# A change to a kernel

A Trainium2 kernel in raw Bass. Each change is traced through the code before it is run; then its result is given, and at the end why.

## The inputs

From the reference program:

~~~python
kernel_name = 'mk_adj_preln_d1_adj_r2_308707'
_drawn_inputs = setup_inputs
def setup_inputs(seed: int=0):
    np.random.seed(seed)
    _w = jnp.asarray
    def _rec_inputs():
        import jax
        import jax.numpy as jnp
        _gk = jax.random.key(seed)
        x = -0.0005146 + 1 * jax.random.normal(jax.random.fold_in(_gk, 1), (8, 1024, 128), jnp.float32)
        _a = jax.random.bernoulli(jax.random.fold_in(_gk, 2), 0.00195312, (8, 1024, 1024))
        _a = jnp.logical_or(_a, jnp.swapaxes(_a, -1, -2))
        _a = jnp.logical_or(_a, jnp.eye(1024, dtype=bool))
        adj = _a.astype(jnp.int32)
        return (x, adj)
    x, adj = _rec_inputs()
    def _L0_gnn_setup():
        import jax, jax.numpy as jnp
        import numpy as np
        B, N, C, OUT, S = (4, 1024, 128, 128, 25)
        DENSITY = 0.008
        key = jax.random.key(seed)
        kA, kX, kW = jax.random.split(key, 3)
        A = jax.random.bernoulli(kA, DENSITY, (B, N, N)).astype(jnp.int32)
        X = jax.random.normal(kX, (B, N, C), dtype=jnp.float32)
        W = jax.random.normal(kW, (2 * C, OUT), dtype=jnp.float32) * np.float32(1.0 / np.sqrt(2 * C))
        b = jnp.zeros((OUT,), dtype=jnp.float32)
        return {'A': A, 'X': X, 'W': W, 'b': b}
    _L0_gnn_all = _L0_gnn_setup()
    _L0_gnn_in = {k: v for k, v in _L0_gnn_all.items() if k in ('W', 'b')}
    del _L0_gnn_all
    return {'x': x, 'adj': adj, 'L0_gnn_W': _L0_gnn_in['W'], 'L0_gnn_b': _L0_gnn_in['b']}
def setup_inputs(seed=0):
    import zlib
    import numpy as np
    out = dict(_drawn_inputs(seed))
    spreads = {'L0_gnn_b': (0.0, 0.1)}
    factors = {}
    for name, (base, spread) in spreads.items():
        noise = np.random.default_rng([zlib.crc32(name.encode()), seed]).standard_normal(out[name].shape)
        drawn = base * np.exp(spread * noise) if base else spread * noise
        out[name] = jnp.asarray(drawn.astype(out[name].dtype))
    for name, factor in factors.items():
        out[name] = (out[name] * factor).astype(out[name].dtype)
    return out
~~~

## The kernel

This version passes the check below.

~~~python
import concourse.bass as bass
from concourse import mybir
from contextlib import ExitStack
F32 = mybir.dt.float32
BF16 = mybir.dt.bfloat16
I32 = mybir.dt.int32
ALU = mybir.AluOpType
ACT = mybir.ActivationFunctionType
AX = mybir.AxisListType
P = 128
EPS = 1e-5
KEEP = 25
STATIC = 4
PAIR = 2
MARK = 128.0
CUT = -4096.0
SEL = 4
PARTS = 3
def gnn_layer(nc, x, adj, w, b, out):
    B, N, C = x.shape
    NQ = N // P
    NT = 4
    GN = NT * P
    HQ = NQ // 2
    G = B * N // GN
    NP = STATIC // PAIR
    XB = 8
    adj_g = adj.rearrange("b (g t p) m -> p (b g) t m", t=NT, p=P)
    x_g = x.rearrange("b (g t p) c -> p (b g) t c", t=NT, p=P)
    out_g = out.rearrange("b (g t p) c -> p (b g) t c", t=NT, p=P)
    ctx = ExitStack()
    with ctx:
        def sb(name, shape, dt):
            return ctx.enter_context(nc.sbuf_tensor(name, shape, dt))
        def pb(name, shape, dt):
            return ctx.enter_context(nc.psum_tensor(name, shape, dt))
        def sem(name):
            return ctx.enter_context(nc.semaphore(name))
        adj_i = sb("adj_i", [P, 2, NT, N], I32)
        adj_a = sb("adj_a", [P, 2, NT, N], BF16)
        maskT = sb("maskT", [P, 2, NQ, GN], BF16)
        rank = sb("rank", [P, 2, NQ, GN], BF16)
        pick = sb("pick", [P, 2, STATIC, HQ, GN], BF16)
        pick_more = sb("pick_more", [P, SEL, GN], BF16)
        xs = sb("xs", [P, XB, NT, C], F32)
        h32 = sb("h32", [P, 2, NT, C], F32)
        hpart = sb("hpart", [P, 2, NQ, PARTS, C], BF16)
        hrest = sb("hrest", [P, NT, C], F32)
        hT = sb("hT", [P, 2, GN], F32)
        acc = sb("acc", [P, NP, PAIR, GN], F32)
        agg = sb("agg", [P, 2, GN], F32)
        y = sb("y", [P, 2, NT, C], F32)
        stats = sb("stats", [P, NT, 6], F32)
        mv = sb("mv", [P, NT, 2], F32)
        std = sb("std", [P, NT], F32)
        rstd = sb("rstd", [P, NT], F32)
        nmr = sb("nmr", [P, NT], F32)
        eps_t = sb("eps_t", [P, 1], F32)
        w_t = sb("w_t", [P, 2, C], F32)
        b_t = sb("b_t", [1, C], F32)
        b_rest = sb("b_rest", [1, C], F32)
        b_row = sb("b_row", [1, PARTS, C], BF16)
        b_parts = sb("b_parts", [PARTS, C], BF16)
        id_b = sb("id_b", [P, P], BF16)
        id_f = sb("id_f", [P, P], F32)
        tri_rank = sb("tri_rank", [P, P], BF16)
        tri_cut = sb("tri_cut", [P, P], BF16)
        ones_b = sb("ones_b", [P, P], BF16)
        count_w = sb("count_w", [P, NQ, NQ + 1], BF16)
        level_neg = sb("level_neg", [P, P], F32)
        one_t = sb("one_t", [P, 1], F32)
        off_by = sb("off_by", [P, 2, GN], BF16)
        chunk_f = sb("chunk_f", [1, NQ], F32)
        most = sb("most", [NQ + 1, 1], F32)
        counts = sb("counts", [1, NQ + 1], F32)
        extra = sb("extra", [1, NQ], F32)
        some = sb("some", [1, NQ], F32)
        keys = sb("keys", [1, NQ], F32)
        KEYS, ACTIVE, LONG = 0, NQ, NQ + 1
        more = sb("more", [1, 2, 16], I32)
        got = [pb(f"got{n}", [P, PAIR, GN], F32) for n in range(NP)]
        got_more = pb("got_more", [P, GN], F32)
        flip = pb("flip", [P, GN], BF16)
        prefix = pb("prefix", [P, GN], F32)
        misc = pb("misc", [P, GN], F32)
        adj_in = [sem("adj_in0"), sem("adj_in1")]
        x_in = sem("x_in")
        w_in = sem("w_in")
        b_in = sem("b_in")
        zeroed = sem("zeroed")
        consts = sem("consts")
        b_split = sem("b_split")
        abs_done = sem("abs_done")
        flip_done = sem("flip_done")
        mask_done = sem("mask_done")
        prefix_done = sem("prefix_done")
        rank_done = sem("rank_done")
        pick_done = sem("pick_done")
        got_done = sem("got_done")
        max_done = sem("max_done")
        off_done = sem("off_done")
        sel_done = sem("sel_done")
        more_got = sem("more_got")
        more_max = sem("more_max")
        joined = sem("joined")
        agg_done = sem("agg_done")
        count_done = sem("count_done")
        most_done = sem("most_done")
        most_row = sem("most_row")
        counts_done = sem("counts_done")
        key_step = sem("key_step")
        more_done = sem("more_done")
        cut_prefix = sem("cut_prefix")
        cut_mask = sem("cut_mask")
        hT_psum = sem("hT_psum")
        hT_done = sem("hT_done")
        fin_done = sem("fin_done")
        y_done = sem("y_done")
        out_st = [sem("out_st0"), sem("out_st1")]
        ln = sem("ln")
        std_done = sem("std_done")
        h_done = sem("h_done")
        split_act = sem("split_act")
        split_pool = sem("split_pool")
        passed = sem("passed")
        LN_OPS = 2 * NT + 2
        KEY_OPS = 5
        CONSTS = 8
        block = ctx.enter_context(nc.Block())
        def wait(eng, s, v):
            if v > 0:
                eng.wait_ge(s, v)
        def wait_apart(eng, s, v):
            eng.wait_ge(s, v)
            eng.sem_inc(passed, 1)
        def further_items(eng, par, item):
            active = eng.value_load(more[0:1, par, ACTIVE:ACTIVE + 1], min_val=0, max_val=NQ)
            with eng.If(active):
                with eng.Fori(0, active) as t:
                    key = eng.value_load(more[0:1, par, bass.ds(t, 1)], min_val=0, max_val=NQ * (P - STATIC) + NQ - 1)
                    with eng.Fori(0, key // NQ) as level:
                        item(key % NQ, level)
                eng.nop()
        @block.sync
        def _(sp):
            def load_adj(g):
                wait(sp, abs_done, NT * (g - 1))
                sp.dma_start(adj_i[:, g % 2, :, :], adj_g[:, g, :, :]).then_inc(adj_in[g % 2], 16)
            def load_x(g):
                sp.wait_ge(x_in, 16 * (g - 3))
                wait(sp, y_done, g - XB + 1)
                sp.dma_start(xs[:, g % XB, :, :], x_g[:, g, :, :]).then_inc(x_in, 16)
            sp.dma_start(xs[:, 0:4, :, :], x_g[:, 0:4, :, :]).then_inc(x_in, 16)
            for g in (0, 1):
                load_adj(g)
            sp.dma_start(w_t[:, :, :], w.rearrange("(two p) o -> p two o", p=P)).then_inc(w_in, 16)
            sp.dma_start(b_t[0:1, :], b.rearrange("(one o) -> one o", one=1)).then_inc(w_in, 16)
            for g in (2, 3):
                load_adj(g)
            sp.wait_ge(b_split, 5)
            for n in range(PARTS):
                sp.dma_start(b_parts[n:n + 1, :], b_row[0:1, n, :]).then_inc(b_in, 16)
            for k in range(G):
                if k + 4 < G:
                    load_adj(k + 4)
                    load_x(k + 4)
                sp.wait_ge(y_done, k + 1)
                sp.dma_start(out_g[:, k, :, :], y[:, k % 2, :, :]).then_inc(out_st[k % 2], 16)
            for par in (0, 1):
                sp.wait_ge(out_st[par], 8 * G)
        @block.gpsimd
        def _(pool):
            g_ = nc.gpsimd
            for t in (id_b, tri_rank, tri_cut, id_f, count_w):
                g_.memset(t[:], 0.0).then_inc(zeroed, 1)
            pool.wait_ge(zeroed, 5)
            for t, v in ((id_b, 1.0), (tri_rank, MARK), (tri_cut, CUT), (id_f, 1.0)):
                g_.affine_select(out=t[:], in_=t[:], compare_op=ALU.not_equal, fill=v, base=0,
                                 pattern=[[-1, P]], channel_multiplier=1).then_inc(zeroed, 1)
            for q in range(NQ):
                g_.memset(count_w[:, q, q:q + 1], 1.0)
                last = g_.memset(count_w[:, q, NQ:NQ + 1], 1.0)
            last.then_inc(consts, 1)
            pool.wait_ge(zeroed, 9)
            for t in (tri_rank, tri_cut):
                g_.affine_select(out=t[:], in_=t[:], compare_op=ALU.is_ge, fill=1.0, base=0,
                                 pattern=[[-1, P]], channel_multiplier=1).then_inc(consts, 1)
            g_.memset(ones_b[:], 1.0).then_inc(consts, 1)
            g_.memset(eps_t[:], EPS).then_inc(consts, 1)
            g_.memset(one_t[:], 1.0).then_inc(consts, 1)
            g_.iota(level_neg[:], pattern=[[-1, P]], base=-int(MARK), channel_multiplier=0,
                    allow_small_or_imprecise_dtypes=True).then_inc(consts, 1)
            g_.iota(chunk_f[:], pattern=[[1, NQ]], base=0, channel_multiplier=0,
                    allow_small_or_imprecise_dtypes=True).then_inc(consts, 1)
            pool.wait_ge(w_in, 32)
            g_.tensor_copy(b_row[0:1, 0, :], b_t[:]).then_inc(b_split, 1)
            pool.wait_ge(b_split, 1)
            g_.tensor_tensor(b_rest[:], b_t[:], b_row[0:1, 0, :], ALU.subtract).then_inc(b_split, 1)
            pool.wait_ge(b_split, 2)
            g_.tensor_copy(b_row[0:1, 1, :], b_rest[:]).then_inc(b_split, 1)
            pool.wait_ge(b_split, 3)
            g_.tensor_tensor(b_t[:], b_rest[:], b_row[0:1, 1, :], ALU.subtract).then_inc(b_split, 1)
            pool.wait_ge(b_split, 4)
            g_.tensor_copy(b_row[0:1, 2, :], b_t[:]).then_inc(b_split, 1)
            def part_of(g, n):
                return hpart[:, (g // 2) % 2, HQ * (g % 2):HQ * (g % 2 + 1), n, :]
            def rest_of_h(g):
                pool.wait_ge(split_act, 2 * g + 1)
                wait(pool, split_pool, 2 * g)
                g_.tensor_tensor(hrest[:], h32[:, g % 2, :, :], part_of(g, 0), ALU.subtract).then_inc(split_pool, 1)
            def third_part(g):
                pool.wait_ge(split_act, 2 * g + 2)
                g_.tensor_tensor(part_of(g, 2), hrest[:], part_of(g, 1), ALU.subtract).then_inc(split_pool, 1)
            def make_keys(g):
                m = more[0:1, g % 2, :]
                pool.wait_ge(counts_done, g + 1)
                wait(pool, agg_done, g - 1)
                g_.tensor_scalar(extra[:], counts[:, 0:NQ], float(-STATIC), 0.0, ALU.add, ALU.max).then_inc(key_step, 1)
                g_.tensor_scalar(m[:, LONG:LONG + 1], counts[:, NQ:NQ + 1], float(-KEEP), 0.0, ALU.add, ALU.max).then_inc(key_step, 1)
                pool.wait_ge(key_step, KEY_OPS * g + 1)
                g_.tensor_scalar(some[:], extra[:], 1.0, None, ALU.min).then_inc(key_step, 1)
                wait(pool, more_done, g)
                g_.tensor_scalar(keys[:], extra[:], float(NQ), None, ALU.mult).then_inc(key_step, 1)
                pool.wait_ge(key_step, KEY_OPS * g + 4)
                g_.tensor_tensor(keys[:], keys[:], chunk_f[:], ALU.add).then_inc(key_step, 1)
            for g in (0, 1):
                rest_of_h(g)
                third_part(g)
                if g == 0:
                    make_keys(0)
            for k in range(G):
                if 0 < k < G - 1:
                    third_part(k + 1)
                if k + 1 < G:
                    make_keys(k + 1)
                if k + 2 < G:
                    rest_of_h(k + 2)
        @block.scalar
        def _(act):
            def absolute(g, t):
                act.wait_ge(adj_in[g % 2], 16 * (g // 2 + 1))
                wait(act, flip_done, NQ * (g - 1))
                nc.scalar.activation(adj_a[:, g % 2, t, :], adj_i[:, g % 2, t, :], ACT.Abs).then_inc(abs_done, 1)
            def mask(g, q):
                act.wait_ge(flip_done, NQ * g + q + 1)
                wait(act, prefix_done, NQ * (g - 1))
                nc.scalar.activation(maskT[:, g % 2, q, :], flip[:], ACT.Sign).then_inc(mask_done, 1)
            def ranks(g, q):
                act.wait_ge(prefix_done, NQ * g + q + 1)
                wait(act, pick_done, STATIC * 2 * (g - 1))
                wait(act, agg_done, g - 1)
                nc.scalar.copy(rank[:, g % 2, q, :], prefix[:]).then_inc(rank_done, 1)
            def deviation(g):
                act.wait_ge(ln, LN_OPS * g + 2 * NT)
                nc.scalar.activation(std[:], mv[:, :, 1], ACT.Sqrt, bias=eps_t[:, 0:1]).then_inc(std_done, 1)
            def normalise(g):
                act.wait_ge(ln, LN_OPS * (g + 1))
                wait(act, hT_psum, g - 1)
                for t in range(NT):
                    nc.scalar.activation(h32[:, g % 2, t, :], xs[:, g % XB, t, :], ACT.Relu,
                                         bias=nmr[:, t:t + 1], scale=rstd[:, t:t + 1]).then_inc(h_done, 1)
            def part_of(g, n):
                return hpart[:, (g // 2) % 2, HQ * (g % 2):HQ * (g % 2 + 1), n, :]
            def first_part(g):
                act.wait_ge(h_done, NT * (g + 1))
                wait(act, agg_done, g - 2)
                nc.scalar.copy(part_of(g, 0), h32[:, g % 2, :, :]).then_inc(split_act, 1)
            def second_part(g):
                act.wait_ge(split_pool, 2 * g + 1)
                nc.scalar.copy(part_of(g, 1), hrest[:]).then_inc(split_act, 1)
            def turned_h(g):
                act.wait_ge(hT_psum, g + 1)
                wait(act, fin_done, g - 1)
                nc.scalar.copy(hT[:, g % 2, :], misc[:]).then_inc(hT_done, 1)
            def row_of_counts(g):
                act.wait_ge(most_row, g + 1)
                wait(act, key_step, KEY_OPS * g)
                nc.scalar.copy(counts[:], misc[0:1, 0:NQ + 1]).then_inc(counts_done, 1)
            def select(g):
                act.wait_ge(more_done, g + 1)
                def item(chunk, level):
                    s = act.snap(sel, min_val=0, max_val=G * NQ * P)
                    wait_apart(act, sel_done, s + 1)
                    wait_apart(act, more_got, s + 1)
                    nc.scalar.activation(off_by[:, bass.ds(s % 2, 1), :], rank[:, g % 2, bass.ds(chunk, 1), :], ACT.Abs,
                                         bias=level_neg[:, bass.ds(level + STATIC, 1)]).then_inc(off_done, 1)
                    wait_apart(act, off_done, s + 1)
                    nc.scalar.activation(pick_more[:, bass.ds(s % SEL, 1), :], off_by[:, bass.ds(s % 2, 1), :], ACT.Relu,
                                         bias=one_t[:, 0:1], scale=-1.0).then_inc(sel_done, 1)
                    act.reg_add(sel, sel, 1)
                further_items(act, g % 2, item)
            sel = act.alloc_register("act_sel")
            act.reg_mov(sel, 0)
            act.sem_inc(sel_done, 2)
            act.wait_ge(consts, CONSTS)
            for t in range(NT):
                absolute(0, t)
            deviation(0)
            normalise(0)
            first_part(0)
            for q in range(NQ):
                mask(0, q)
                if q == 2:
                    second_part(0)
                if q < NT:
                    absolute(1, q)
            row_of_counts(0)
            deviation(1)
            normalise(1)
            first_part(1)
            for q in range(NQ):
                ranks(0, q)
                mask(1, q)
                if q == 2:
                    second_part(1)
                if q < NT:
                    absolute(2, q)
            for k in range(G):
                for q in range(NQ):
                    if q >= HQ and k + 1 < G:
                        ranks(k + 1, 2 * q - NQ)
                    if q == HQ:
                        select(k)
                    if q == 5 and k + 2 < G:
                        deviation(k + 2)
                    if k + 2 < G:
                        mask(k + 2, q)
                    if q < NT and k + 3 < G:
                        absolute(k + 3, q)
                    if q >= HQ and k + 1 < G:
                        ranks(k + 1, 2 * q - NQ + 1)
                    if q == 0 and 0 < k < G - 1:
                        second_part(k + 1)
                    if q == 1 and k + 1 < G:
                        row_of_counts(k + 1)
                    if q == 3:
                        turned_h(k)
                    if q == 6 and k + 2 < G:
                        normalise(k + 2)
                        first_part(k + 2)
        @block.tensor
        def _(pe):
            pe.sem_inc(more_got, SEL)
            further = pe.alloc_register("pe_further")
            pe.reg_mov(further, 0)
            cuts = pe.alloc_register("pe_cuts")
            pe.reg_mov(cuts, 0)
            def transpose(g, q):
                pe.wait_ge(abs_done, NT * (g + 1))
                wait(pe, mask_done, NQ * g + q)
                for t in range(NT):
                    last = nc.tensor.transpose(flip[:, t * P:(t + 1) * P], adj_a[:, g % 2, t, q * P:(q + 1) * P], id_b[:])
                last.then_inc(flip_done, 1)
            def number(g, q):
                pe.wait_ge(mask_done, NQ * g + q + 1)
                wait(pe, rank_done, NQ * g + q)
                nc.tensor.matmul(prefix[:], tri_rank[:], maskT[:, g % 2, q, :], start=True, stop=True).then_inc(prefix_done, 1)
            def count(g):
                pe.wait_ge(mask_done, NQ * (g + 1))
                wait(pe, hT_done, g - 1)
                for q in range(NQ):
                    last = nc.tensor.matmul(misc[0:NQ + 1, :], count_w[:, q, :], maskT[:, g % 2, q, :],
                                            start=(q == 0), stop=(q == NQ - 1))
                last.then_inc(count_done, 1)
            def count_row(g):
                pe.wait_ge(most_done, g + 1)
                nc.tensor.matmul(misc[0:1, 0:NQ + 1], most[:, 0:1], id_f[0:NQ + 1, 0:NQ + 1],
                                 start=True, stop=True).then_inc(most_row, 1)
            def cut(g):
                pe.wait_ge(more_done, g + 1)
                wait(pe, rank_done, NQ * g)
                with pe.If(pe.value_load(more[0:1, g % 2, LONG:LONG + 1], min_val=0, max_val=N)):
                    done = pe.snap(cuts, min_val=0, max_val=NQ * G)
                    for n, q in enumerate(range(NQ - 1, -1, -1)):
                        if n:
                            pe.wait_ge(cut_mask, done + n)
                        for before in range(q):
                            nc.tensor.matmul(prefix[:], ones_b[:], maskT[:, g % 2, before, :], start=(before == 0), stop=False)
                        nc.tensor.matmul(prefix[:], tri_cut[:], maskT[:, g % 2, q, :], start=(q == 0), stop=True).then_inc(cut_prefix, 1)
                    pe.wait_ge(cut_mask, done + NQ)
                    pe.reg_add(cuts, cuts, NQ)
                pe.nop()
            def gather(k, q):
                if q % HQ == 0:
                    pe.wait_ge(split_pool, 2 * (k - k % 2 + q // HQ + 1))
                for n in range(NP):
                    wait(pe, max_done, NP * (NQ * k + q - 1) + n + 1)
                    for i in range(PAIR):
                        j = PAIR * n + i
                        if q % HQ == 0:
                            pe.wait_ge(pick_done, STATIC * (2 * k + q // HQ) + j + 1)
                        for part in range(PARTS):
                            last = nc.tensor.matmul(got[n][:, i, :], hpart[:, (k // 2) % 2, q, part, :], pick[:, q // HQ, j, q % HQ, :],
                                                    start=(part == 0), stop=(part == PARTS - 1))
                    last.then_inc(got_done, 1)
            def gather_more(k):
                def item(chunk, level):
                    d = pe.snap(further, min_val=0, max_val=G * NQ * P)
                    pe.wait_ge(sel_done, d + 3)
                    pe.wait_ge(more_max, d + 1)
                    for part in range(PARTS):
                        last = nc.tensor.matmul(got_more[:], hpart[:, (k // 2) % 2, bass.ds(chunk, 1), part, :].rearrange("p o c -> p (o c)"),
                                                pick_more[:, bass.ds(d % SEL, 1), :], start=(part == 0), stop=(part == PARTS - 1))
                    last.then_inc(more_got, 1)
                    pe.reg_add(further, further, 1)
                further_items(pe, k % 2, item)
            def turn_h(g):
                pe.wait_ge(h_done, NT * (g + 1))
                wait(pe, y_done, g)
                pe.wait_ge(counts_done, min(g + 2, G))
                for t in range(NT):
                    last = nc.tensor.transpose(misc[:, t * P:(t + 1) * P], h32[:, g % 2, t, :], id_f[:])
                last.then_inc(hT_psum, 1)
            def finish(g):
                pe.wait_ge(agg_done, g + 1)
                pe.wait_ge(hT_done, min(g + 1, G))
                pe.wait_ge(counts_done, min(g + 3, G) if g + 1 < G else G)
                if g == 0:
                    pe.wait_ge(w_in, 32)
                    pe.wait_ge(b_in, 16 * PARTS)
                for t in range(NT):
                    o = misc[:, t * P:(t + 1) * P]
                    nc.tensor.matmul(o, hT[:, g % 2, t * P:(t + 1) * P], w_t[:, 0, :], start=True, stop=False)
                    nc.tensor.matmul(o, ones_b[0:PARTS, :], b_parts[:], start=False, stop=False)
                    last = nc.tensor.matmul(o, agg[:, g % 2, t * P:(t + 1) * P], w_t[:, 1, :], start=False, stop=True)
                last.then_inc(fin_done, 1)
            pe.wait_ge(consts, CONSTS)
            for q in range(NQ):
                transpose(0, q)
            count(0)
            count_row(0)
            cut(0)
            for q in range(NQ):
                number(0, q)
                transpose(1, q)
            for k in range(G):
                for q in range(NQ):
                    if q == HQ + 1:
                        gather_more(k)
                    if q >= HQ and k + 1 < G:
                        number(k + 1, 2 * q - NQ)
                    gather(k, q)
                    if k + 2 < G:
                        transpose(k + 2, q)
                    if q >= HQ and k + 1 < G:
                        number(k + 1, 2 * q - NQ + 1)
                    if q == 0 and k + 1 < G:
                        count(k + 1)
                    if q == 1 and k + 1 < G:
                        count_row(k + 1)
                    if q == 2 and k > 0:
                        finish(k - 1)
                    if q == 3:
                        turn_h(k)
                        if k + 1 < G:
                            cut(k + 1)
            finish(G - 1)
        @block.vector
        def _(dve):
            v = nc.vector
            dve.sem_inc(more_max, 1)
            further = dve.alloc_register("dve_further")
            dve.reg_mov(further, 0)
            cuts = dve.alloc_register("dve_cuts")
            dve.reg_mov(cuts, 0)
            def moments(g):
                dve.wait_ge(x_in, 16 * (max(g, 3) - 2))
                for t in range(NT):
                    v.bn_stats(stats[:, t, :], xs[:, g % XB, t, :]).then_inc(ln, 1)
                for t in range(NT):
                    dve.wait_ge(ln, LN_OPS * g + t + 1)
                    v.bn_aggr(mv[:, t, :], stats[:, t, :]).then_inc(ln, 1)
            def scale_bias(g):
                dve.wait_ge(std_done, g + 1)
                wait(dve, h_done, NT * g)
                v.reciprocal(rstd[:], std[:]).then_inc(ln, 1)
                dve.wait_ge(ln, LN_OPS * g + 2 * NT + 1)
                v.scalar_tensor_tensor(nmr[:], mv[:, :, 0], -1.0, rstd[:], ALU.mult, ALU.mult).then_inc(ln, 1)
            def picks(g, half):
                dve.wait_ge(rank_done, NQ * g + HQ * (half + 1))
                wait(dve, got_done, NP * (NQ * (g - 1) + HQ * (half + 1)))
                for j in range(STATIC):
                    v.tensor_scalar(pick[:, half, j, :, :], rank[:, g % 2, HQ * half:HQ * (half + 1), :], MARK + j, None,
                                    ALU.is_equal).then_inc(pick_done, 1)
            def most_of(g):
                dve.wait_ge(count_done, g + 1)
                v.reduce_max(most[:, 0:1], misc[0:NQ + 1, :], AX.X).then_inc(most_done, 1)
            def sort_keys(g):
                dve.wait_ge(key_step, KEY_OPS * (g + 1))
                with nc.allow_low_precision(reason="a sum of NQ values 0 or 1"):
                    v.reduce_sum(more[0:1, g % 2, ACTIVE:ACTIVE + 1], some[:], AX.X)
                v.max(more[0:1, g % 2, KEYS:KEYS + NQ], keys[:]).then_inc(more_done, 1)
            def cut(g):
                dve.wait_ge(more_done, g + 1)
                with dve.If(dve.value_load(more[0:1, g % 2, LONG:LONG + 1], min_val=0, max_val=N)):
                    done = dve.snap(cuts, min_val=0, max_val=NQ * G)
                    for n, q in enumerate(range(NQ - 1, -1, -1)):
                        dve.wait_ge(cut_prefix, done + n + 1)
                        v.tensor_scalar(maskT[:, g % 2, q, :], prefix[:], CUT + KEEP - 1, None, ALU.is_le).then_inc(cut_mask, 1)
                    dve.reg_add(cuts, cuts, NQ)
                dve.nop()
            def maxima(k, q):
                for n in range(NP):
                    pair = NP * (NQ * k + q) + n
                    dve.wait_ge(got_done, pair + 1)
                    if q == 0:
                        wait(dve, agg_done, k)
                        v.tensor_scalar(acc[:, n, :, :], got[n][:], 0.0, None, ALU.max).then_inc(max_done, 1)
                    else:
                        dve.wait_ge(max_done, pair + 1 - NP)
                        v.tensor_tensor(acc[:, n, :, :], acc[:, n, :, :], got[n][:], ALU.max).then_inc(max_done, 1)
            def maxima_more(k, q):
                dve.wait_ge(max_done, NP * (NQ * k + q + 1))
                def item(chunk, level):
                    d = dve.snap(further, min_val=0, max_val=G * NQ * P)
                    dve.wait_ge(more_got, d + 1 + SEL)
                    dve.wait_ge(more_max, d + 1)
                    v.tensor_tensor(acc[:, 0, 0, :], acc[:, 0, 0, :], got_more[:], ALU.max).then_inc(more_max, 1)
                    dve.reg_add(further, further, 1)
                further_items(dve, k % 2, item)
                dve.wait_ge(more_max, dve.snap(further, min_val=0, max_val=G * NQ * P) + 1)
            def join(k):
                dve.wait_ge(max_done, NP * NQ * (k + 1))
                v.tensor_tensor(acc[:, 0, :, :], acc[:, 0, :, :], acc[:, 1, :, :], ALU.max).then_inc(joined, 1)
                dve.wait_ge(joined, k + 1)
                v.tensor_tensor(agg[:, k % 2, :], acc[:, 0, 0, :], acc[:, 0, 1, :], ALU.max).then_inc(agg_done, 1)
            def output(g):
                dve.wait_ge(fin_done, g + 1)
                wait(dve, out_st[g % 2], 16 * (g // 2))
                v.scalar_tensor_tensor(y[:, g % 2, :, :], misc[:].rearrange("p (t c) -> p t c", t=NT), 0.0,
                                       xs[:, g % XB, :, :], ALU.max, ALU.add).then_inc(y_done, 1)
            for g in (0, 1):
                moments(g)
                scale_bias(g)
                if g == 0:
                    most_of(0)
                    sort_keys(0)
                    cut(0)
            picks(0, 0)
            for k in range(G):
                for q in range(NQ):
                    if q == HQ + 1:
                        maxima_more(k, q - 1)
                    maxima(k, q)
                    if q == 0 and k + 1 < G:
                        most_of(k + 1)
                    if q == 1:
                        picks(k, 1)
                    if q == 2 and k + 1 < G:
                        sort_keys(k + 1)
                    if q == 2 and k > 0:
                        output(k - 1)
                    if q == 3 and k + 1 < G:
                        cut(k + 1)
                    if q == 4 and k + 2 < G:
                        moments(k + 2)
                    if q == 6 and k + 2 < G:
                        scale_bias(k + 2)
                    if q == 6 and k + 1 < G:
                        picks(k + 1, 0)
                join(k)
            output(G - 1)
_INS = ['x', 'adj', 'L0_gnn_W', 'L0_gnn_b']
_OUTS = [((8, 1024, 128), 'float32')]
def kernel(**inputs):
    import numpy as _np
    import concourse.bacc as _bacc
    from concourse import mybir as _mybir
    from concourse.bass_utils import run_bass_kernel_spmd as _run
    nc = _bacc.Bacc("TRN2", target_bir_lowering=False, num_devices=1)
    arrays, args = {}, []
    for name in _INS:
        a = _np.ascontiguousarray(inputs[name])
        arrays[f"in_{name}_dram"] = a
        args.append(nc.dram_tensor(f"in_{name}_dram", a.shape, _mybir.dt.from_np(a.dtype), kind="ExternalInput").ap())
    for i, (shape, dtype) in enumerate(_OUTS):
        dt = _mybir.dt.from_np(_np.dtype(dtype))
        args.append(nc.dram_tensor(f"out_{i}_dram", shape, dt, kind="ExternalOutput").ap())
    gnn_layer(nc, *args)
    r = _run(nc, [arrays], core_ids=[0])
    got = tuple(r.results[0][f"out_{i}_dram"] for i in range(len(_OUTS)))
    return got[0]
~~~

## The check

Each version is built for the chip and then run in the instruction-level simulator with its race detector on. The run must end, and the outputs must be finite and agree with the reference within bounds. A version can fail by a data race, a semaphore race, a deadlock, NaN or inf, wrong values, a read of memory that it has not written, or a refusal by the build. The simulator fills memory that was never written with NaN and refuses most reads of bytes that still belong to an earlier tile.

## Change 1, to the kernel above

~~~diff
--- before.py
+++ after.py
@@ -76,7 +76,7 @@
         extra = sb("extra", [1, NQ], F32)
         some = sb("some", [1, NQ], F32)
         keys = sb("keys", [1, NQ], F32)
-        KEYS, ACTIVE, LONG = 0, NQ, NQ + 1
+        KEYS, ACTIVE, LONG, TOTAL = 0, NQ, NQ + 1, NQ + 2
         more = sb("more", [1, 2, 16], I32)
         got = [pb(f"got{n}", [P, PAIR, GN], F32) for n in range(NP)]
         got_more = pb("got_more", [P, GN], F32)
@@ -278,6 +278,7 @@
                 nc.scalar.copy(counts[:], misc[0:1, 0:NQ + 1]).then_inc(counts_done, 1)
             def select(g):
                 act.wait_ge(more_done, g + 1)
+                act.wait_ge(rank_done, NQ * (g + 1))
                 def item(chunk, level):
                     s = act.snap(sel, min_val=0, max_val=G * NQ * P)
                     wait_apart(act, sel_done, s + 1)
@@ -316,11 +317,12 @@
                 if q < NT:
                     absolute(2, q)
             for k in range(G):
+                if 0 < k < G - 1:
+                    second_part(k + 1)
+                select(k)
                 for q in range(NQ):
                     if q >= HQ and k + 1 < G:
                         ranks(k + 1, 2 * q - NQ)
-                    if q == HQ:
-                        select(k)
                     if q == 5 and k + 2 < G:
                         deviation(k + 2)
                     if k + 2 < G:
@@ -329,8 +331,6 @@
                         absolute(k + 3, q)
                     if q >= HQ and k + 1 < G:
                         ranks(k + 1, 2 * q - NQ + 1)
-                    if q == 0 and 0 < k < G - 1:
-                        second_part(k + 1)
                     if q == 1 and k + 1 < G:
                         row_of_counts(k + 1)
                     if q == 3:
@@ -380,20 +380,20 @@
                     pe.wait_ge(cut_mask, done + NQ)
                     pe.reg_add(cuts, cuts, NQ)
                 pe.nop()
-            def gather(k, q):
-                if q % HQ == 0:
+            def gather(k, q, n):
+                if q % HQ == 0 and n == 0:
                     pe.wait_ge(split_pool, 2 * (k - k % 2 + q // HQ + 1))
-                for n in range(NP):
-                    wait(pe, max_done, NP * (NQ * k + q - 1) + n + 1)
-                    for i in range(PAIR):
-                        j = PAIR * n + i
-                        if q % HQ == 0:
-                            pe.wait_ge(pick_done, STATIC * (2 * k + q // HQ) + j + 1)
-                        for part in range(PARTS):
-                            last = nc.tensor.matmul(got[n][:, i, :], hpart[:, (k // 2) % 2, q, part, :], pick[:, q // HQ, j, q % HQ, :],
-                                                    start=(part == 0), stop=(part == PARTS - 1))
-                    last.then_inc(got_done, 1)
+                wait(pe, max_done, NP * (NQ * k + q - 1) + n + 1)
+                for i in range(PAIR):
+                    j = PAIR * n + i
+                    if q % HQ == 0:
+                        pe.wait_ge(pick_done, STATIC * (2 * k + q // HQ) + j + 1)
+                    for part in range(PARTS):
+                        last = nc.tensor.matmul(got[n][:, i, :], hpart[:, (k // 2) % 2, q, part, :], pick[:, q // HQ, j, q % HQ, :],
+                                                start=(part == 0), stop=(part == PARTS - 1))
+                last.then_inc(got_done, 1)
             def gather_more(k):
+                pe.wait_ge(split_pool, 2 * (k - k % 2 + 2))
                 def item(chunk, level):
                     d = pe.snap(further, min_val=0, max_val=G * NQ * P)
                     pe.wait_ge(sel_done, d + 3)
@@ -435,15 +435,16 @@
                 transpose(1, q)
             for k in range(G):
                 for q in range(NQ):
-                    if q == HQ + 1:
-                        gather_more(k)
                     if q >= HQ and k + 1 < G:
                         number(k + 1, 2 * q - NQ)
-                    gather(k, q)
+                    gather(k, q, 0)
+                    if q >= HQ and k + 1 < G:
+                        number(k + 1, 2 * q - NQ + 1)
+                    gather(k, q, 1)
+                    if q == 1:
+                        gather_more(k)
                     if k + 2 < G:
                         transpose(k + 2, q)
-                    if q >= HQ and k + 1 < G:
-                        number(k + 1, 2 * q - NQ + 1)
                     if q == 0 and k + 1 < G:
                         count(k + 1)
                     if q == 1 and k + 1 < G:
@@ -476,10 +477,10 @@
                 v.reciprocal(rstd[:], std[:]).then_inc(ln, 1)
                 dve.wait_ge(ln, LN_OPS * g + 2 * NT + 1)
                 v.scalar_tensor_tensor(nmr[:], mv[:, :, 0], -1.0, rstd[:], ALU.mult, ALU.mult).then_inc(ln, 1)
-            def picks(g, half):
+            def picks(g, half, levels):
                 dve.wait_ge(rank_done, NQ * g + HQ * (half + 1))
                 wait(dve, got_done, NP * (NQ * (g - 1) + HQ * (half + 1)))
-                for j in range(STATIC):
+                for j in levels:
                     v.tensor_scalar(pick[:, half, j, :, :], rank[:, g % 2, HQ * half:HQ * (half + 1), :], MARK + j, None,
                                     ALU.is_equal).then_inc(pick_done, 1)
             def most_of(g):
@@ -489,6 +490,8 @@
                 dve.wait_ge(key_step, KEY_OPS * (g + 1))
                 with nc.allow_low_precision(reason="a sum of NQ values 0 or 1"):
                     v.reduce_sum(more[0:1, g % 2, ACTIVE:ACTIVE + 1], some[:], AX.X)
+                with nc.allow_low_precision(reason="a sum of NQ whole numbers up to P"):
+                    v.reduce_sum(more[0:1, g % 2, TOTAL:TOTAL + 1], extra[:], AX.X)
                 v.max(more[0:1, g % 2, KEYS:KEYS + NQ], keys[:]).then_inc(more_done, 1)
             def cut(g):
                 dve.wait_ge(more_done, g + 1)
@@ -511,13 +514,15 @@
                         v.tensor_tensor(acc[:, n, :, :], acc[:, n, :, :], got[n][:], ALU.max).then_inc(max_done, 1)
             def maxima_more(k, q):
                 dve.wait_ge(max_done, NP * (NQ * k + q + 1))
-                def item(chunk, level):
-                    d = dve.snap(further, min_val=0, max_val=G * NQ * P)
-                    dve.wait_ge(more_got, d + 1 + SEL)
-                    dve.wait_ge(more_max, d + 1)
-                    v.tensor_tensor(acc[:, 0, 0, :], acc[:, 0, 0, :], got_more[:], ALU.max).then_inc(more_max, 1)
-                    dve.reg_add(further, further, 1)
-                further_items(dve, k % 2, item)
+                total = dve.value_load(more[0:1, k % 2, TOTAL:TOTAL + 1], min_val=0, max_val=NQ * P)
+                with dve.If(total):
+                    with dve.Fori(0, total) as _:
+                        d = dve.snap(further, min_val=0, max_val=G * NQ * P)
+                        dve.wait_ge(more_got, d + 1 + SEL)
+                        dve.wait_ge(more_max, d + 1)
+                        v.tensor_tensor(acc[:, 0, 0, :], acc[:, 0, 0, :], got_more[:], ALU.max).then_inc(more_max, 1)
+                        dve.reg_add(further, further, 1)
+                    dve.nop()
                 dve.wait_ge(more_max, dve.snap(further, min_val=0, max_val=G * NQ * P) + 1)
             def join(k):
                 dve.wait_ge(max_done, NP * NQ * (k + 1))
@@ -536,16 +541,16 @@
                     most_of(0)
                     sort_keys(0)
                     cut(0)
-            picks(0, 0)
+            picks(0, 0, range(STATIC))
             for k in range(G):
                 for q in range(NQ):
-                    if q == HQ + 1:
-                        maxima_more(k, q - 1)
                     maxima(k, q)
+                    if q == 1:
+                        maxima_more(k, q)
                     if q == 0 and k + 1 < G:
                         most_of(k + 1)
-                    if q == 1:
-                        picks(k, 1)
+                    if q < STATIC:
+                        picks(k, 1, [q])
                     if q == 2 and k + 1 < G:
                         sort_keys(k + 1)
                     if q == 2 and k > 0:
@@ -556,8 +561,9 @@
                         moments(k + 2)
                     if q == 6 and k + 2 < G:
                         scale_bias(k + 2)
-                    if q == 6 and k + 1 < G:
-                        picks(k + 1, 0)
+                    if q >= NQ - 2 and k + 1 < G:
+                        first = PAIR * (q - (NQ - 2))
+                        picks(k + 1, 0, range(first, first + PAIR))
                 join(k)
             output(G - 1)
 _INS = ['x', 'adj', 'L0_gnn_W', 'L0_gnn_b']
~~~

### Trace

1. The hunks in order.
 - `TOTAL = NQ + 2` is index 10 of `more` [1, 2, 16].
 - `select` gains a wait on `rank_done`.
 - On the scalar engine, `second_part(k + 1)` and `select(k)` move to the top of trip k.
 - `gather` takes `n` (bank pairs `got[0]`, `got[1]`); `gather_more` gains a wait on `split_pool`.
 - On the tensor engine, the odd `number` goes between the two gathers, and `gather_more` goes to q=1, before `transpose`.
 - `picks` takes `levels`.
 - `sort_keys` adds a `reduce_sum` of `extra` into TOTAL.
 - `maxima_more` loops `total` times and moves to q=1.
 - The `picks` calls are spread over q=0..3 and q=6..7.
 Sizes: NQ=8, HQ=4, G=16, NT=4. No buffer grows.

2. TOTAL: does 10 clash? KEYS takes 0..7, ACTIVE 8, LONG 9; 10 is free and below 16. The F32 to I32 sum sits inside `allow_low_precision`, like the ACTIVE sum. Both operands are SBUF on partition 0. `extra` holds whole numbers up to 124, so the sum stays under 1024 and is exact.

3. Who writes `extra` before the sum, and who overwrites it? `sort_keys(g)` waits `key_step >= 5*(g+1)`, after all five gpsimd operations. `make_keys(g+1)` rewrites `extra` before its `wait(pool, more_done, g)`, so that wait does not protect it. The earlier one does: `pool.wait_ge(counts_done, g + 2)`. That count needs `row_of_counts(g+1)`, which needs `most_row`, which needs `most_of(g+1)` on the vector engine. Before `most_of(g+1)` the vector engine passed `cut(g)`'s `dve.wait_ge(more_done, g + 1)`, and `more_done` is raised by the `v.max` after the new sum on a strict FIFO engine. For g=0: `sort_keys(0)`, `cut(0)`, then `most_of(1)` at k=0, q=0. The overwrite is ordered.

4. Is TOTAL visible to the vector engine's `value_load`? `maxima_more(k)` does not wait on `more_done` itself, but `cut(k)` did, at trip k-1, q=3 (for k=0, in the prologue). TOTAL of slot k%2 is next written by `sort_keys(k+2)` at trip k+1, q=2, after this load in the vector engine's own order.

5. Does the vector count equal the other engines' counts? They run `active` keys with `key // NQ` levels each. A key is 8*extra+chunk, sorted descending, so the first `active` keys are exactly those with extra of at least 1. Their levels add up to sum(extra) = TOTAL. With extras (2,0,1,0,...): active 2, three items, TOTAL 3. With none, all three skip. The nesting of `If`, `Fori` and `nop` is that of `further_items`, without the inner `Fori` over levels.

6. Accumulator order. At q=1, `maxima(k,1)` is issued; `maxima_more(k,1)` waits `max_done >= 2*(8k+2)`, which is that pass complete. Each item waits `more_max >= d+1`. The closing wait is `further+1`, so `maxima(k,2)` sees the last item. The q=0 overwrite of `acc` is already past. For `got_more`, the tensor engine waits `more_max >= d+1` before writing and the vector engine waits `more_got >= d+1+SEL` before reading; the bank is never shared in time.

7. Can the early `select(k)` stall everything? With over four items it needs `gather_more(k)`, and with over five also `maxima_more(k)`. Tensor engine work before `gather_more(k)`:
 - `gather(k,0,·)` needs the picks made at trip k-1.
 - `transpose(k+2,0)` needs `abs_done >= 4*(k+3)` and `mask_done >= 8*(k+2)`. Group k+2's absolutes and group k+1's masks were issued in scalar trip k-1, or in the prologue for k=0.
 - `count(k+1)` needs `mask_done >= 8*(k+2)` and `hT_done >= k`, from `turned_h(k-1)` at trip k-1, q=3.
 - `gather(k,1,·)` needs `maxima(k,0)`.
 `transpose(k+2,1)`, which needs `mask(k+2,0)` behind `select`, comes after `gather_more`. The vector engine before `maxima_more`: `most_of(k+1)` needs `count(k+1)`, and `picks(k,1,[0])` needs `rank_done >= 8*(k+1)`, finished in scalar trip k-1. No cycle there.

8. `gather_more` now waits `split_pool >= 2*(k - k%2 + 2)`. For k=0: 4, so `third_part(1)`, fed by the prologue's `second_part(1)`. For k=2: 8, so `third_part(3)`, first in gpsimd trip 2, needing `second_part(3)`. That stands before `select(2)` in the new order; had it stayed at q=0 there would be a cycle. For k=14: 32, with `third_part(15)` and `second_part(15)` both under `0 < k < G - 1`. For k=15: 32 again, already met. `second_part(k+1)` itself needs `rest_of_h(k+1)` at gpsimd trip k-1, behind `make_keys(k)`, which needs `row_of_counts(k)` from scalar trip k-1, q=1. All eight chunks of `hpart` are therefore complete before a dynamic chunk is read.

9. `rank` for `select(k)`: the new wait `rank_done >= 8*(k+1)` covers all eight chunks, issued in trip k-1 or the prologue. `ranks(k+1)` writes the other slot; `ranks(k+2)` waits `agg_done >= k+1`, behind every item of k.

10. The odd `number`, before `gather(k,q,1)`: at q=4, `number(k+1,1)` needs `rank_done >= 8*(k+1)+1`, from `ranks(k+1,0)`, first in scalar q=4. That needs scalar q=3 done: `mask(k+2,3)` (tensor q=3) and `turned_h(k)`, since `turn_h(k)` is at tensor q=3. At q=6, `number(k+1,5)` needs `ranks(k+1,4)`, after scalar q=5: `deviation(k+2)` from vector q=4, `mask(k+2,5)` from tensor q=5. At q=7, `number(k+1,7)` needs `ranks(k+1,6)`, after `normalise(k+2)`, which needs vector `scale_bias(k+2)` at q=6 after `gather(k,6,1)`, already issued. No cycle. The `prefix` bank stays guarded by `rank_done`.

11. Split `picks`. Issue order stays half 0 levels 0..3, then half 1 levels 0..3, so the counts `STATIC*(2k+half)+j+1` still name the right level. Overwriting half 1 waits `got_done >= 2*8*k`, all gathers of k-1. Half 0 of k+1 waits `got_done >= 2*(8k+4)`, the q<4 gathers of k, and `rank_done >= 8*(k+1)+4`, from scalar q=4 and 5. `first` is 0 at q=6 and 2 at q=7. `gather(k,4,n)` needs the q=0..3 picks, none of which waits on it.

12. `gather(k,q,0)` and `gather(k,q,1)` run in the same order, so `got_done` and `max_done` keep their pair numbering. The `split_pool` wait, taken at n=0 only, still precedes n=1 on the same queue.

13. Weighing: no fault was found. The riskiest new access is the vector engine's sum over `extra`, rewritten by gpsimd before its `more_done` wait; `pool.wait_ge(counts_done, g + 1)` closes it through `most_of`. The riskiest new wait is the early `select`, closed by `second_part` before it and `gather_more` before `transpose`. The forecast is that the version passes.

Verdict before the run: it passes the check (chance of passing: 88 in 100).

### Result

The version passed the check.

## Why change 1 passed

A near version failed with a data race:

~~~text
RaceCondition: Single-core race (core 0)
READ(hpart) without proper synchronization with prior op WRITE(hpart) which is Pool instruction #51, but this READ is only synchronized with Pool instructions through #50.
Prior Instruction I-229 :  PL TensorTensor wait:S[split_act]>=4 out=[dt.bfloat16@hpart_set+1792:[[6144, 128], [384, 4], [1, 128]]] in=[dt.float32@hrest_set:[[512, 128], [1, 512]], dt.bfloat16@hpart_set+1664:[[6144, 128], [384, 4], [1, 128]]] op=AluOpType.subtract  update:S[split_pool]++1
[cut]
~~~

From that version to this one:

~~~diff
--- before.py
+++ after.py
@@ -279,4 +279,5 @@
             def select(g):
                 act.wait_ge(more_done, g + 1)
+                act.wait_ge(rank_done, NQ * (g + 1))
                 def item(chunk, level):
                     s = act.snap(sel, min_val=0, max_val=G * NQ * P)
@@ -317,4 +318,6 @@
                     absolute(2, q)
             for k in range(G):
+                if 0 < k < G - 1:
+                    second_part(k + 1)
                 select(k)
                 for q in range(NQ):
@@ -329,6 +332,4 @@
                     if q >= HQ and k + 1 < G:
                         ranks(k + 1, 2 * q - NQ + 1)
-                    if q == 0 and 0 < k < G - 1:
-                        second_part(k + 1)
                     if q == 1 and k + 1 < G:
                         row_of_counts(k + 1)
@@ -393,4 +394,5 @@
                 last.then_inc(got_done, 1)
             def gather_more(k):
+                pe.wait_ge(split_pool, 2 * (k - k % 2 + 2))
                 def item(chunk, level):
                     d = pe.snap(further, min_val=0, max_val=G * NQ * P)
~~~

The easiest place to break was the `hpart` read in `gather_more(k)`, moved from q=5 to q=1. Its `chunk` comes from a register and can name any of eight chunks, so both groups of the pair that holds k (`k - k % 2` and the next) must be fully split first.

At q=1 of an even k the tensor engine's own `split_pool` waits for this pair are, without the new one, only `gather(k, 0, 0)`'s, for 2 at k=0. In the starting kernel `gather(k, 4)` had already waited for 4, which protected the read there.

The near version's message names the write: `wait:S[split_act]>=4`, at +1792 = 4·3·128 + 2·128 elements, is `third_part(1)`, chunks 4 to 7, part 2. The reader is not named; by elimination it is `gather_more(0)`, since every other tensor engine read of chunks 4 to 7 of this pair comes after `gather(0, 4, 0)`'s wait for 4. The line `pe.wait_ge(split_pool, 2 * (k - k % 2 + 2))` asks for 4, that write's own increment.

For k=2 it asks for 8, which needs `second_part(3)`. Hence `second_part(k + 1)` stands before `select(k)`; behind it, a select with over four items would wait for `gather_more(2)` while that waits for `second_part(3)`. That cycle is not run.

The rule comes from the code and the message: to be safe for any index, a register-indexed read must be ordered, here by a wait, after every earlier write it may reach.

On a chip. No chip run of this version is shown, and a pass in the simulator leaves that open.

The trace in hindsight. The forecast was right. Step 8 decided it: it computed the new `split_pool` wait for k=0, 2, 14 and 15 and closed the read on all eight chunks.

Step 8 also says of the old place of `second_part`, "had it stayed at q=0 there would be a cycle". That holds only when a group has more than four items: `more_got` starts at 4, so `select(2)` passes four unaided. Step 7 states this condition.

The other recounted numbers agree with the code. Step 13 ranks the `extra` rewrite as riskiest, though the near version's run broke at `hpart`. The pass settles the doubts over TOTAL, `extra` and the moved waits for this input in the simulator.

To carry over. When a register-indexed read moves earlier, list every write the index can reach and check that a wait on the new path covers the last of them. Then check that the added wait's producer is not queued behind something that waits for the moved block.
